# A change to a kernel

A Trainium2 kernel in Tile. Each change is traced through the code before it is run; then its result is given, and at the end why.

## The reference

~~~python
import numpy as np
import jax
import jax.numpy as jnp
def _softmax(x, axis=-1):
    return jax.nn.softmax(x, axis=axis)
def _gelu(x):
    return jax.nn.gelu(x, approximate=True)
def _silu(x):
    return jax.nn.silu(x)
def _sigmoid(x):
    return jax.nn.sigmoid(x)
def _layernorm(x, axis=-1, eps=1e-05):
    m = jnp.mean(x, axis=axis, keepdims=True)
    v = jnp.var(x, axis=axis, keepdims=True)
    return (x - m) / jnp.sqrt(v + eps)
def _scatter_add(tgt, idx, src, axis=0):
    return tgt.at[idx].add(src)
def _segment_sum(src, seg, n):
    return jax.ops.segment_sum(src, seg, n)
kernel_name = 'mk_macaron_d1_jaxref_r4_c5503c'
def setup_inputs(seed: int=0):
    np.random.seed(seed)
    _w = jnp.asarray
    def _L0_attn_setup():
        import jax, jax.numpy as jnp
        import numpy as np
        from jax import lax
        BLOCK_LEN = 128
        NEG_INF = -1000000000.0
        key = jax.random.key(seed)
        ks = jax.random.split(key, 8)
        N, L, Dm = (2, 2048, 1024)
        W, H, dh = (256, 16, 64)
        s = lambda fan: 1.0 / np.sqrt(fan)
        return {'inputs': jax.random.normal(ks[0], (N, L, Dm), jnp.float32), 'conv_w': jax.random.normal(ks[1], (3, Dm, 3 * W), jnp.float32) * s(3 * Dm), 'conv_b': jnp.zeros((3 * W,), jnp.float32), 'wq': jax.random.normal(ks[2], (W, H, dh), jnp.float32) * s(W), 'bq': jnp.zeros((H, dh), jnp.float32), 'wk': jax.random.normal(ks[3], (W, H, dh), jnp.float32) * s(W), 'bk': jnp.zeros((H, dh), jnp.float32), 'wv': jax.random.normal(ks[4], (W, H, dh), jnp.float32) * s(W), 'bv': jnp.zeros((H, dh), jnp.float32), 'wo': jax.random.normal(ks[5], (H, dh, W), jnp.float32) * s(H * dh), 'bo': jnp.zeros((W,), jnp.float32), 'proj_w': jax.random.normal(ks[6], (W, Dm), jnp.float32) * s(W), 'proj_b': jnp.zeros((Dm,), jnp.float32)}
    _L0_attn_in = _L0_attn_setup()
    def _L0_ffn_setup():
        import jax, jax.numpy as jnp
        import numpy as np
        @jax.custom_vjp
        def ste_sign(w):
            return jnp.sign(w)
        def _ste_fwd(w):
            return (jnp.sign(w), w)
        def _ste_bwd(w, g):
            mask = ((w > -1) & (w < 1)).astype(g.dtype)
            return (g * mask,)
        ste_sign.defvjp(_ste_fwd, _ste_bwd)
        key = jax.random.key(seed)
        k = jax.random.split(key, 6)
        B, S, H, O, E = (4, 512, 1024, 1024, 8)
        return {'x': jax.random.normal(k[0], (B, S, H), dtype=jnp.float32), 'weight': jax.random.normal(k[1], (O, H), dtype=jnp.float32) * 0.02, 'bias': jax.random.normal(k[2], (O,), dtype=jnp.float32) * 0.02, 'gate_w': jax.random.normal(k[3], (E, H), dtype=jnp.float32) * 0.02, 'in_channel_scale': jax.random.normal(k[4], (E, H), dtype=jnp.float32), 'out_channel_scale': jax.random.normal(k[5], (E, O), dtype=jnp.float32)}
    _L0_ffn_in = _L0_ffn_setup()
    _d = {'L0_attn_inputs': _L0_attn_in['inputs'], 'L0_attn_conv_w': _L0_attn_in['conv_w'], 'L0_attn_conv_b': _L0_attn_in['conv_b'], 'L0_attn_wq': _L0_attn_in['wq'], 'L0_attn_bq': _L0_attn_in['bq'], 'L0_attn_wk': _L0_attn_in['wk'], 'L0_attn_bk': _L0_attn_in['bk'], 'L0_attn_wv': _L0_attn_in['wv'], 'L0_attn_bv': _L0_attn_in['bv'], 'L0_attn_wo': _L0_attn_in['wo'], 'L0_attn_bo': _L0_attn_in['bo'], 'L0_attn_proj_w': _L0_attn_in['proj_w'], 'L0_attn_proj_b': _L0_attn_in['proj_b'], 'L0_ffn_weight': _L0_ffn_in['weight'], 'L0_ffn_bias': _L0_ffn_in['bias'], 'L0_ffn_gate_w': _L0_ffn_in['gate_w'], 'L0_ffn_in_channel_scale': _L0_ffn_in['in_channel_scale'], 'L0_ffn_out_channel_scale': _L0_ffn_in['out_channel_scale']}
    _x0 = _d['L0_attn_inputs']
    _d['L0_attn_inputs'] = jax.random.normal(jax.random.fold_in(jax.random.key(seed), 1), (1, 2048, 1024), dtype=_x0.dtype)
    del _x0
    return _d
def reference(L0_attn_inputs, L0_attn_conv_w, L0_attn_conv_b, L0_attn_wq, L0_attn_bq, L0_attn_wk, L0_attn_bk, L0_attn_wv, L0_attn_bv, L0_attn_wo, L0_attn_bo, L0_attn_proj_w, L0_attn_proj_b, L0_ffn_weight, L0_ffn_bias, L0_ffn_gate_w, L0_ffn_in_channel_scale, L0_ffn_out_channel_scale):
    def _L0_attn_ref(inputs, conv_w, conv_b, wq, bq, wk, bk, wv, bv, wo, bo, proj_w, proj_b):
        import jax, jax.numpy as jnp
        import numpy as np
        from jax import lax
        BLOCK_LEN = 128
        NEG_INF = -1000000000.0
        N, L, Dm = inputs.shape
        x = lax.conv_general_dilated(inputs, conv_w, window_strides=(1,), padding='SAME', dimension_numbers=('NWC', 'WIO', 'NWC')) + conv_b
        q, k, v = jnp.split(x, 3, axis=-1)
        W_ = q.shape[-1]
        nb = L // BLOCK_LEN
        q = q.reshape(N * nb, BLOCK_LEN, W_)
        k = k.reshape(N * nb, BLOCK_LEN, W_)
        v = v.reshape(N * nb, BLOCK_LEN, W_)
        dh = wq.shape[-1]
        qh = jnp.einsum('btd,dhe->bthe', q, wq) + bq
        kh = jnp.einsum('btd,dhe->bthe', k, wk) + bk
        vh = jnp.einsum('btd,dhe->bthe', v, wv) + bv
        scale = 1.0 / jnp.sqrt(jnp.asarray(dh, qh.dtype))
        scores = jnp.einsum('bqhe,bkhe->bhqk', qh * scale, kh)
        causal = jnp.tril(jnp.ones((BLOCK_LEN, BLOCK_LEN), bool))
        scores = jnp.where(causal, scores, NEG_INF)
        p = jax.nn.softmax(scores, axis=-1)
        o = jnp.einsum('bhqk,bkhe->bqhe', p, vh)
        o = jnp.einsum('bqhe,hed->bqd', o, wo) + bo
        o = o.reshape(N, L, W_)
        return o @ proj_w + proj_b
    def _L0_ffn_ref(x, weight, bias, gate_w, in_channel_scale, out_channel_scale):
        import jax, jax.numpy as jnp
        import numpy as np
        @jax.custom_vjp
        def ste_sign(w):
            return jnp.sign(w)
        def _ste_fwd(w):
            return (jnp.sign(w), w)
        def _ste_bwd(w, g):
            mask = ((w > -1) & (w < 1)).astype(g.dtype)
            return (g * mask,)
        ste_sign.defvjp(_ste_fwd, _ste_bwd)
        B, S, H = x.shape
        xf = x.reshape(-1, H)
        router_logits = xf @ gate_w.T
        routing = jax.nn.softmax(router_logits.astype(jnp.float32), axis=1).astype(x.dtype)
        in_scale = routing @ in_channel_scale
        out_scale = routing @ out_channel_scale
        wb = ste_sign(weight)
        out = xf * in_scale @ wb.T * out_scale + bias
        return out.reshape(B, S, -1)
    x = L0_attn_inputs
    x = x + 0.5 * _L0_ffn_ref(_layernorm(x, axis=-1), L0_ffn_weight, L0_ffn_bias, L0_ffn_gate_w, L0_ffn_in_channel_scale, L0_ffn_out_channel_scale)
    x = x + _L0_attn_ref(_layernorm(x, axis=-1), L0_attn_conv_w, L0_attn_conv_b, L0_attn_wq, L0_attn_bq, L0_attn_wk, L0_attn_bk, L0_attn_wv, L0_attn_bv, L0_attn_wo, L0_attn_bo, L0_attn_proj_w, L0_attn_proj_b)
    x = x + 0.5 * _L0_ffn_ref(_layernorm(x, axis=-1), L0_ffn_weight, L0_ffn_bias, L0_ffn_gate_w, L0_ffn_in_channel_scale, L0_ffn_out_channel_scale)
    return x
_drawn_inputs = setup_inputs
def setup_inputs(seed=0):
    import zlib
    import numpy as np
    out = dict(_drawn_inputs(seed))
    spreads = {'L0_attn_conv_b': (0.0, 0.1),
     'L0_attn_bq': (0.0, 0.8),
     'L0_attn_bk': (0.0, 0.8),
     'L0_attn_bv': (0.0, 0.1),
     'L0_attn_bo': (0.0, 0.1),
     'L0_attn_proj_b': (0.0, 0.1)}
    factors = {'L0_ffn_bias': 8.0}
    for name, (base, spread) in spreads.items():
        noise = np.random.default_rng([zlib.crc32(name.encode()), seed]).standard_normal(out[name].shape)
        drawn = base * np.exp(spread * noise) if base else spread * noise
        out[name] = jnp.asarray(drawn.astype(out[name].dtype))
    for name, factor in factors.items():
        out[name] = (out[name] * factor).astype(out[name].dtype)
    return out
~~~

## The kernel

This version passes the check below.

~~~python
from contextlib import ExitStack
import concourse.bass as bass
import concourse.tile as tile
from concourse import mybir
from concourse.bass import ds, ts
from concourse.masks import make_identity
from concourse._compat import with_exitstack
F32 = mybir.dt.float32
F32R = mybir.dt.float32r
DRAM = bass.MemoryType.DRAM
AF = mybir.ActivationFunctionType
ALU = mybir.AluOpType
AX = mybir.AxisListType
PSUM = bass.MemoryType.PSUM
P = 128
NB = 512
EPS = 1e-5
NEG_INF = -1.0e9
@with_exitstack
def kernel_body(
    ctx: ExitStack,
    tc: tile.TileContext,
    x: bass.AP,
    conv_w: bass.AP,
    conv_b: bass.AP,
    wq: bass.AP,
    bq: bass.AP,
    wk: bass.AP,
    bk: bass.AP,
    wv: bass.AP,
    bv: bass.AP,
    wo: bass.AP,
    bo: bass.AP,
    proj_w: bass.AP,
    proj_b: bass.AP,
    weight_t: bass.AP,
    bias: bass.AP,
    gate_t: bass.AP,
    ics: bass.AP,
    ocs: bass.AP,
    out: bass.AP,
):
    nc = tc.nc
    T, D = x.shape
    E = ics.shape[0]
    W, HE = wq.shape
    DH = 64
    NT = T // P
    DC = D // P
    NW = conv_w.shape[0]
    WC = W // P
    NHP = HE // P
    NG = T // NB
    BPG = NB // P
    NH2 = D // NB
    QC = 32
    QSCALE = 1.0 / (DH**0.5)
    def pool(stack, name, bufs, **kw):
        return stack.enter_context(tc.tile_pool(name=name, bufs=bufs, reuse_waits="tile", **kw))
    const = pool(ctx, "const", 1)
    spill = pool(ctx, "spill", 1, space=DRAM)
    small = pool(ctx, "small", 4)
    banks = {n: pool(ctx, f"ps_{n}", 2, space=PSUM) for n in ("mm", "acc", "tr", "sm")}
    def bank(kind, shape, name):
        return banks[kind].tile(shape, F32, name=name, tag=kind)
    fw = pool(ctx, "fw", 1)
    sw = fw.tile([P, DC, D], F32R, name="sw")
    tables = fw.tile([P, NB], F32R, name="tables")
    assert NH2 == 2 and 16 * E == P
    hbias = fw.tile([P, D], F32, name="hbias")
    b1 = ctx.enter_context(ExitStack())
    cwp = pool(b1, "cwp", 6)
    up = pool(b1, "up", 1)
    vp05 = pool(b1, "vp05", 1)
    tf = b1.enter_context(ExitStack())
    xlp = pool(tf, "xlp", 2, side="right")
    vsp = pool(tf, "vsp", 1, side="right")
    ring = b1.enter_context(ExitStack())
    xring = pool(ring, "xring", 7, side="right")
    xwp = pool(ring, "xwp", 3, side="right")
    xnp = pool(ring, "xnp", 2, side="right")
    x1 = {}
    def load_x(t):
        x1[t] = xring.tile([P, D], F32, name=f"x1_{t}", tag="x1")
        nc.sync.dma_start(out=x1[t], in_=x[ts(t, P), :])
    def pin(ins):
        tc.keep_in_program_order(ins)
    ident = const.tile([P, P], F32, name="ident")
    make_identity(nc, ident)
    nhalf = const.tile([P, 1], F32, name="nhalf")
    nc.gpsimd.memset(nhalf, -0.5)
    gate_sb = const.tile([P, DC, QC], F32, name="gate_sb")
    nc.gpsimd.memset(gate_sb, 0.0)
    halves = const.tile([1, P], F32, name="halves")
    nc.gpsimd.memset(halves, 0.5)
    fold = const.tile([P, E], F32, name="fold")
    lower = const.tile([P, 1], F32, name="lower")
    sides = const.tile([P, 1], F32, name="sides")
    def small_constants():
        nc.vector.tensor_copy(fold, ident[:, 0:E])
        for j in range(1, 4):
            nc.vector.tensor_tensor(fold, fold, ident[:, ds(j * QC, E)], ALU.add)
        half = ident.rearrange("p (g h j) -> p g h j", g=4, h=2)[:, :, 1, :]
        nc.vector.tensor_reduce(lower, half, AX.XY, ALU.add)
        nc.vector.tensor_scalar(sides, lower, -2.0, 1.0, ALU.mult, ALU.add)
    def table_loads(tmp):
        raw = tmp[:, 0, 0:NB]
        for n, src in enumerate((ics, ocs)):
            for h in range(NH2):
                nc.gpsimd.dma_start(
                    out=raw[ts(2 * n + h, QC), :],
                    in_=src[:, ts(h, NB)].unsqueeze(0).broadcast_to([4, E, NB]),
                )
        return raw
    def table_terms(raw, upper):
        nc.vector.tensor_scalar(raw, raw, lower, None, ALU.mult)
        nc.vector.scalar_tensor_tensor(tables, upper.bitcast(F32), sides, raw, ALU.mult, ALU.add)
    conv_b_sb = const.tile([P, NW], F32, name="conv_b_sb")
    bq_sb = const.tile([P, NHP], F32, name="bq_sb")
    bk_sb = const.tile([P, NHP], F32, name="bk_sb")
    bv_sb = const.tile([P, NHP], F32, name="bv_sb")
    bo_sb = const.tile([P, WC], F32, name="bo_sb")
    def normalize(dst, src, name, pinned=False, on_vector=False):
        stats = small.tile([P, NH2, 6], F32, name=f"st_{name}", tag="stats")
        for h in range(NH2):
            ins = nc.vector.bn_stats(out=stats[:, h, :], in_=src[:, ts(h, NB)])
            if pinned:
                pin(ins)
        mv = small.tile([P, 2], F32, name=f"mv_{name}", tag="mv")
        nc.vector.bn_aggr(out=mv, in_=stats)
        rstd = small.tile([P, 1], F32, name=f"rs_{name}", tag="rstd")
        nc.vector.tensor_scalar(rstd, mv[:, 1:2], EPS, None, ALU.add)
        nc.gpsimd.tensor_tensor(rstd, rstd, nhalf, ALU.pow)
        if on_vector:
            nc.vector.tensor_scalar(dst, src, mv[:, 0:1], rstd, ALU.subtract, ALU.mult)
            return
        shift = small.tile([P, 1], F32, name=f"sh_{name}", tag="shift")
        nc.gpsimd.tensor_scalar(shift, mv[:, 0:1], rstd, -1.0, ALU.mult, ALU.mult)
        nc.scalar.activation(dst, src, AF.Identity, bias=shift, scale=rstd)
    class Ffn:
        def __init__(self, name, work, xnp, first, end, row, ahead, after, beside):
            self.name, self.work, self.xnp, self.first, self.end = name, work, xnp, first, end
            self.row, self.ahead, self.after, self.beside = row, ahead, after, beside
            self.xns, self.xnTs, self.lgps, self.routs, self.rTs, self.oscs, self.ys = ({} for _ in range(7))
        def norm(self, t, pinned=False, on_vector=False):
            for n in range(t, min(t + 2, self.end)):
                self.ahead(n)
            self.xns[t] = self.xnp.tile([P, D], F32, name=f"xn_{self.name}_{t}", tag="xn")
            normalize(self.xns[t], self.row(t), f"{self.name}_{t}", pinned, on_vector)
        def add_bias(self, t):
            nc.gpsimd.dma_start(out=self.row(t), in_=hbias, accum_op=ALU.add)
        def transpose(self, t, copy=nc.scalar.copy):
            xn = self.xns.pop(t)
            xnT = self.work.tile([P, DC, P], F32, name=f"xnT_{self.name}_{t}", tag="xnT", bufs=3)
            for h in range(DC // 4):
                tr = bank("tr", [P, 4, P], f"tr_{self.name}_{t}_{h}")
                for c in range(4):
                    nc.tensor.transpose(tr[:, c, :], xn[:, ts(4 * h + c, P)], ident)
                copy(xnT[:, 4 * h : 4 * h + 4, :], tr)
            self.xnTs[t] = xnT
        def gate(self, t):
            xnT = self.xnTs[t]
            lgp = bank("sm", [P, P], f"lgp_{self.name}_{t}")
            for c in range(DC):
                nc.tensor.matmul(
                    lgp[ts(c % 4, QC), :],
                    lhsT=gate_sb[:, c, :],
                    rhs=xnT[:, c, :],
                    start=(c < 4),
                    stop=(c >= DC - 4),
                )
            lgs = small.tile([P, P], F32, name=f"lgs_{self.name}_{t}", tag="lgs", bufs=2)
            nc.scalar.copy(lgs, lgp)
            self.lgps[t] = lgs
        def route(self, t):
            lg = bank("sm", [P, E], f"lg_{self.name}_{t}")
            nc.tensor.matmul(lg, lhsT=self.lgps.pop(t), rhs=fold, start=True, stop=True)
            nmax = small.tile([P, 1], F32, name=f"nm_{self.name}_{t}", tag="nmax")
            nc.vector.tensor_reduce(nmax, lg, AX.X, ALU.max, negate=True)
            rout = small.tile([P, E], F32, name=f"ro_{self.name}_{t}", tag="rout")
            rsum = small.tile([P, 1], F32, name=f"rsum_{self.name}_{t}", tag="rsum")
            nc.scalar.activation(rout, lg, AF.Exp, bias=nmax, accum_out=rsum)
            nc.vector.reciprocal(rsum, rsum)
            rhl = small.tile([P, 8, 2, E], F32R, name=f"rhl_{self.name}_{t}", tag="rhl")
            copies = rout.unsqueeze(1).broadcast_to([P, 8, E])
            nc.vector.tensor_scalar(rhl[:, :, 0, :], copies, rsum, None, ALU.mult)
            nc.vector.scalar_tensor_tensor(
                rhl[:, :, 1, :], copies, rsum, rhl[:, :, 0, :].bitcast(F32), ALU.mult, ALU.subtract
            )
            self.routs[t] = rhl
        def turn(self, t):
            rt = bank("sm", [P, P], f"rt_{self.name}_{t}")
            nc.tensor.transpose(rt, self.routs.pop(t).bitcast(F32).rearrange("p a b e -> p (a b e)"), ident)
            rT = small.tile([P, P], F32R, name=f"rT_{self.name}_{t}", tag="rT", bufs=2)
            nc.vector.tensor_copy(rT, rt)
            self.rTs[t] = rT
        def scale(self, t, copy=nc.scalar.copy):
            xnT, rT = self.xnTs.pop(t), self.rTs[t]
            yhl = self.work.tile([P, 2, DC, P], F32R, name=f"y_{self.name}_{t}", tag="y")
            scs = [bank("tr", [P, 4, P], f"is_{self.name}_{t}_{h}") for h in range(NH2)]
            for c in range(4):
                for h, sc in enumerate(scs):
                    nc.tensor.matmul(
                        sc[:, c, :],
                        lhsT=tables[ts(h, QC), ts(c, P)],
                        rhs=rT[ts(h, QC), :],
                        start=True,
                        stop=True,
                    )
            for h, sc in enumerate(scs):
                y = xnT[:, 4 * h : 4 * h + 4, :]
                nc.vector.tensor_tensor(y, y, sc, ALU.mult)
                yh, yl = (yhl[:, n, 4 * h : 4 * h + 4, :] for n in range(2))
                copy(yh, y)
                nc.gpsimd.tensor_tensor(yl, y, yh.bitcast(F32), ALU.subtract)
            self.ys[t] = yhl
        def out_scale(self, t):
            rT = self.rTs.pop(t)
            osc = self.work.tile([P, D], F32, name=f"os_{self.name}_{t}", tag="osc")
            pos = [bank("acc", [P, NB], f"po_{self.name}_{t}_{h}") for h in range(NH2)]
            for h, po in enumerate(pos):
                rows = ts(NH2 + h, QC)
                nc.tensor.matmul(po, lhsT=rT[rows, :], rhs=tables[rows, :], start=True, stop=True)
            for h, po in enumerate(pos):
                nc.scalar.mul(osc[:, ts(h, NB)], po, 0.5)
            self.oscs[t] = osc
        def main(self, t, *halves, between=None):
            y, osc, xrow = self.ys[t], self.oscs[t], self.row(t)
            pms = {h: bank("mm", [P, NB], f"pm_{self.name}_{t}_{h}") for h in halves}
            for c in range(DC):
                if between and c == DC - 2:
                    between()
                for h, pm in pms.items():
                    for n in range(2):
                        nc.tensor.matmul(
                            pm,
                            lhsT=y[:, n, c, :],
                            rhs=sw[:, c, ts(h, NB)],
                            start=(c == 0 and n == 0),
                            stop=(c == DC - 1 and n == 1),
                        )
            for h, pm in pms.items():
                o, xt = osc[:, ts(h, NB)], xrow[:, ts(h, NB)]
                nc.vector.tensor_tensor(pm, pm, o, ALU.mult)
                nc.vector.tensor_tensor(xt, xt, pm, ALU.add)
            if NH2 - 1 in pms:
                del self.ys[t], self.oscs[t]
        def fill(self):
            a = self.first
            return [
                lambda: (self.norm(a), self.add_bias(a), self.norm(a + 1, True), self.add_bias(a + 1)),
                lambda: self.on(self.transpose, a),
                lambda: self.on(self.gate, a),
                lambda: (self.on(self.route, a), self.on(self.transpose, a + 1)),
                lambda: (self.on(self.turn, a), self.on(self.gate, a + 1)),
                lambda: (self.on(self.scale, a), self.on(self.out_scale, a)),
                lambda: (self.on(self.route, a + 1), self.norm(a + 2, True), self.add_bias(a + 2)),
                lambda: (self.on(self.transpose, a + 2), self.on(self.turn, a + 1)),
                lambda: (self.on(self.gate, a + 2), self.norm(a + 3, True), self.add_bias(a + 3)),
            ]
        def on(self, stage, t, *more):
            if self.first <= t < self.end:
                stage(t, *more)
        def run(self):
            for t in range(self.first, self.end):
                self.on(self.norm, t + 4, t == self.first)
                self.on(self.add_bias, t + 4)
                if t + 1 not in self.ys:
                    self.on(self.scale, t + 1)
                self.on(self.route, t + 2)
                begun = t not in self.ys
                if not begun:
                    self.main(t, 0)
                self.on(self.transpose, t + 3)
                self.on(self.out_scale, t + 1)
                if not begun:
                    self.main(t, 1)
                self.on(self.turn, t + 2)
                self.on(self.gate, t + 3)
                self.on(self.after, t - 1)
                self.beside(t)
    NK = 6
    SCALES = (1.0 / 4, -1.0 / 6, -1.0 / 6, 1.0 / 24, 1.0 / 24, 1.0)
    HALVES = 2
    TH = T // HALVES
    NQ = TH // 4
    QT = P // 4
    TPH = NT // HALVES
    ROW = QT + 1
    LEFT, RIGHT = 3 * ROW - 1, QT
    win_dram = [spill.tile([P, DC, 4 * ROW], F32, name=f"win_{t}") for t in range(NT)]
    v_dram = [spill.tile([P, NK, TPH, DC * QT], F32, name=f"v_{half}") for half in range(HALVES)]
    x2, xws, xls, V = {}, {}, {}, {}
    def next_x(t):
        if t not in x1:
            load_x(t)
    def window(t):
        if t not in xws:
            xws[t] = xwp.tile([P, DC, 4 * ROW], F32, name=f"xw_{t}", tag="xw")
            nc.gpsimd.memset(xws[t][:, :, 2 * ROW - 1 :: 2 * ROW], 0.0)
            if t == 0:
                nc.gpsimd.memset(xws[t][:, :, LEFT : LEFT + 1], 0.0)
            if t == NT - 1:
                nc.gpsimd.memset(xws[t][:, :, RIGHT : RIGHT + 1], 0.0)
        return xws[t]
    def norm_transpose(t):
        xn = xnp.tile([P, D], F32, name=f"x2n_{t}", tag="xn")
        x2[t] = spill.tile([P, D], F32, name=f"x2_{t}")
        nc.sync.dma_start(out=x2[t], in_=x1[t])
        normalize(xn, x1.pop(t), f"x2_{t}")
        xw = window(t)
        for h in range(DC // 4):
            tr = bank("acc", [P, 4, P], f"tr2_{t}_{h}")
            for c in range(4):
                nc.tensor.transpose(tr[:, c, :], xn[:, ts(4 * h + c, P)], ident)
            rows4 = xw[:, 4 * h : 4 * h + 4, :].rearrange("p c (k q) -> p c k q", q=ROW)
            nc.scalar.copy(rows4[:, :, :, 0:QT], tr.rearrange("p c (q k) -> p c k q", k=4))
        if t > 0:
            nc.gpsimd.tensor_copy(xws[t - 1][:, :, RIGHT : RIGHT + 1], xw[:, :, 0:1])
            nc.sync.dma_start(out=win_dram[t - 1], in_=xws.pop(t - 1))
        if t + 1 < NT:
            nc.gpsimd.tensor_copy(window(t + 1)[:, :, LEFT : LEFT + 1], xw[:, :, LEFT + QT : LEFT + ROW])
        else:
            nc.sync.dma_start(out=win_dram[t], in_=xws.pop(t))
    def load_window(t):
        xls[t] = xlp.tile([P, DC, 4 * ROW], F32, name=f"xl_{t}", tag="xl")
        nc.sync.dma_start(out=xls[t], in_=win_dram[t])
    def transform(n):
        t, second = divmod(n, 2)
        if not second:
            vs = vsp.tile([P, NK, DC, QT], F32, name=f"vs_{t}", tag="vs")
            xls[t] = xls[t], vs
        xl, vs = xls[t]
        d = [xl[:, :, ds(at, QT)] for at in (LEFT, 0, ROW, 2 * ROW, LEFT + 1, 1)]
        v = [vs[:, k, :, :] for k in range(NK)]
        tmp = vsp.tile([P, DC, QT], F32, name=f"vt_{n}", tag="vt")
        if not second:
            nc.vector.scalar_tensor_tensor(v[1], d[2], -4.0, d[4], ALU.mult, ALU.add)
            nc.vector.scalar_tensor_tensor(tmp, d[1], -4.0, d[3], ALU.mult, ALU.add)
            nc.vector.tensor_tensor(v[2], v[1], tmp, ALU.subtract)
            nc.vector.tensor_tensor(v[1], v[1], tmp, ALU.add)
            nc.vector.tensor_tensor(v[3], d[4], d[2], ALU.subtract)
            nc.vector.tensor_tensor(v[0], d[0], d[2], ALU.subtract)
        else:
            nc.vector.scalar_tensor_tensor(v[0], v[0], 4.0, v[3], ALU.mult, ALU.add)
            nc.vector.tensor_tensor(tmp, d[3], d[1], ALU.subtract)
            nc.vector.scalar_tensor_tensor(v[4], tmp, -2.0, v[3], ALU.mult, ALU.add)
            nc.vector.scalar_tensor_tensor(v[3], tmp, 2.0, v[3], ALU.mult, ALU.add)
            nc.vector.tensor_tensor(v[5], d[5], d[3], ALU.subtract)
            nc.vector.scalar_tensor_tensor(v[5], tmp, -4.0, v[5], ALU.mult, ALU.add)
            nc.sync.dma_start(
                out=v_dram[t // TPH][:, :, t % TPH, :], in_=vs.rearrange("p k c q -> p k (c q)")
            )
    def beside(t):
        for n in range(2 * TPH):
            if t == 4 + n * 11 // (2 * TPH):
                transform(n)
        for n in range(TPH):
            if t + 1 == 4 + 2 * n * 11 // (2 * TPH):
                load_window(n)
        if t == NT - 3:
            load_g(0, 0)
            load_g(0, 1)
        if t == NT - 2:
            load_v(0, vp05, (0, 5))
    def load_v(half, vp, ks):
        for k in ks:
            V[half, k] = vp.tile([P, TPH, DC, QT], F32, name=f"v_{half}_{k}", tag=f"v{k}")
            nc.sync.dma_start(out=V[half, k].rearrange("p t c q -> p t (c q)"), in_=v_dram[half][:, k])
    gs, us = {}, {}
    def load_g(half, w):
        for j in range(3):
            gs[half, w, j] = cwp.tile([P, DC, P], F32, name=f"g_{half}_{w}_{j}", tag="cw")
            nc.sync.dma_start(out=gs[half, w, j], in_=conv_w[w, :, j])
    qkv_dram = [[spill.tile([P, TH], F32, name=f"qkv_{half}_{w}") for w in range(NW)] for half in range(HALVES)]
    def taps(half, w, ks):
        g = [gs[half, w, j] for j in range(3)]
        u = us.setdefault((half, w), {})
        for k in ks:
            u[k] = up.tile([P, DC, P], F32, name=f"u_{half}_{w}_{k}", tag=f"u{k}")
        su = up.tile([P, DC, P], F32, name=f"su_{half}_{w}_{ks[0]}", tag="su")
        if ks[0] == 1:
            pin(nc.vector.tensor_tensor(su, g[0], g[2], ALU.add))
            nc.vector.tensor_tensor(u[1], su, g[1], ALU.add)
            nc.vector.tensor_tensor(u[2], su, g[1], ALU.subtract)
        else:
            nc.vector.scalar_tensor_tensor(su, g[2], 4.0, g[0], ALU.mult, ALU.add)
            nc.vector.scalar_tensor_tensor(u[3], g[1], 2.0, su, ALU.mult, ALU.add)
            nc.vector.scalar_tensor_tensor(u[4], g[1], -2.0, su, ALU.mult, ALU.add)
    PAIRS = ((0, 5), (1, 2), (3, 4))
    def conv(half, mp):
        order = [(w, i) for w in range(NW) for i in range(len(PAIRS))]
        if half == 0:
            order.insert(1, order.pop(len(PAIRS)))
        ms = {}
        for at, (w, i) in enumerate(order):
            m = ms.setdefault(w, {})
            acc = bank("mm" if at % 2 == 0 else "acc", [P, 2, NQ], f"cv_{half}_{w}_{i}")
            for n, k in enumerate(PAIRS[i]):
                uk = gs[half, w, 0 if k == 0 else 2] if i == 0 else us[half, w][k]
                for c in range(DC):
                    nc.tensor.matmul(
                        acc[:, n, :].rearrange("p (t q) -> p t q", q=QT),
                        lhsT=uk[:, c, :],
                        rhs=V[half, k][:, :, c, :],
                        start=(c == 0),
                        stop=(c == DC - 1),
                    )
            for n, k in enumerate(PAIRS[i]):
                m[k] = mp.tile([P, NQ], F32, name=f"m_{half}_{w}_{k}", tag=f"m{k}", bufs=2 if i == 0 else 1)
                if k == 1:
                    nc.scalar.activation(
                        m[k], acc[:, n, :], AF.Identity, bias=conv_b_sb[:, w : w + 1], scale=SCALES[k]
                    )
                else:
                    nc.scalar.mul(m[k], acc[:, n, :], SCALES[k])
            if i == len(PAIRS) - 1:
                if half + 1 < HALVES or w + 2 < NW:
                    load_g(half + (w + 2) // NW, (w + 2) % NW)
                ahead = divmod(half * NW + w + 1, NW)
                if ahead[0] < HALVES:
                    taps(*ahead, (1, 2))
                y = mp.tile([P, NQ, 4], F32, name=f"y4_{half}_{w}", tag="y4")
                pp, rr = (mp.tile([P, NQ], F32, name=f"c_{half}_{w}_{n}", tag=f"c{n}", bufs=1) for n in range(2))
                qq, ss = m[2], m[4]
                nc.vector.tensor_tensor(pp, m[1], m[2], ALU.add)
                nc.vector.tensor_tensor(qq, m[1], m[2], ALU.subtract)
                nc.vector.tensor_tensor(rr, m[3], m[4], ALU.add)
                nc.vector.tensor_tensor(ss, m[3], m[4], ALU.subtract)
                nc.vector.tensor_tensor(m[0], m[0], pp, ALU.add)
                nc.vector.tensor_tensor(y[:, :, 0], m[0], rr, ALU.add)
                nc.vector.scalar_tensor_tensor(y[:, :, 1], ss, 2.0, qq, ALU.mult, ALU.add)
                nc.vector.scalar_tensor_tensor(y[:, :, 2], rr, 4.0, pp, ALU.mult, ALU.add)
                nc.vector.tensor_tensor(m[5], m[5], qq, ALU.add)
                nc.vector.scalar_tensor_tensor(y[:, :, 3], ss, 8.0, m[5], ALU.mult, ALU.add)
                nc.sync.dma_start(out=qkv_dram[half][w], in_=y.rearrange("p q j -> p (q j)"))
                if ahead[0] < HALVES:
                    taps(*ahead, (3, 4))
            if half == 0 and at < 2 * TPH:
                transform(2 * TPH + at)
                if at % 2 == 0 and at + 2 < 2 * TPH:
                    load_window(TPH + at // 2 + 1)
    def begin(ffn, work):
        raws = {}
        def load_raw(c):
            raws[c] = cwp.tile([P, D], F32, name=f"raw_{c}", tag="cw")
            nc.sync.dma_start(out=raws[c], in_=weight_t[ts(c, P), :])
        def sign(*chunks):
            for c in chunks:
                nc.scalar.activation(sw[:, c, :], raws[c], AF.Sign)
        tmp = work.tile([P, 2, D], F32, name="tables_raw", tag="y")
        upper = work.tile([P, 2, D], F32R, name="tables_upper", tag="y")[:, 0, 0:NB]
        rows = work.tile([P, D], F32, name="gate_rows", tag="osc")[0:DC, :]
        brow = work.tile([P, D], F32, name="bias_row", tag="osc")[0:1, :]
        nc.scalar.dma_start(out=rows, in_=gate_t.rearrange("(c p) e -> c (p e)", p=P))
        nc.scalar.dma_start(out=brow, in_=bias)
        load_x(0)
        load_x(1)
        for c in range(6):
            load_raw(c)
        load_x(2)
        raw = table_loads(tmp)
        small_constants()
        gt = bank("sm", [P, E, DC], "gt")
        for e in range(E):
            nc.tensor.transpose(gt[:, e, :], rows.rearrange("c (p e) -> c e p", e=E)[:, e, :], ident[0:DC, 0:DC])
        nc.scalar.copy(gate_sb[:, :, 0:E], gt.rearrange("p e c -> p c e"))
        ffn.norm(0)
        ffn.norm(1, on_vector=True)
        ffn.transpose(0)
        ffn.transpose(1, nc.vector.tensor_copy)
        for h in range(NH2):
            hb = bank("acc", [P, NB], f"hb_{h}")
            nc.tensor.matmul(hb, lhsT=halves, rhs=brow[:, ts(h, NB)], start=True, stop=True)
            nc.vector.tensor_copy(hbias[:, ts(h, NB)], hb)
        ffn.add_bias(0)
        ffn.add_bias(1)
        ffn.gate(0)
        nc.scalar.copy(upper, raw)
        ffn.route(0)
        table_terms(raw, upper)
        ffn.gate(1)
        sign(0)
        load_raw(6)
        ffn.turn(0)
        ffn.route(1)
        sign(1)
        load_raw(7)
        load_x(3)
        ffn.scale(0)
        ffn.turn(1)
        sign(2, 3)
        ffn.scale(1, nc.vector.tensor_copy)
        sign(4, 5)
        ffn.norm(2, on_vector=True)
        ffn.add_bias(2)
        sign(6)
        ffn.out_scale(0)
        sign(7)
        def third():
            ffn.transpose(2, nc.vector.tensor_copy)
            ffn.norm(3, on_vector=True)
            ffn.add_bias(3)
        ffn.main(0, 0, 1, between=third)
        ffn.gate(2)
    with ExitStack() as ph:
        work = pool(ph, "work1", 2, side="right")
        ffn = Ffn("f1", work, xnp, 0, NT, lambda t: x1[t], next_x, norm_transpose, beside)
        with tc.manual_schedule():
            begin(ffn, work)
        for dst, src in ((conv_b_sb, conv_b), (bq_sb, bq), (bk_sb, bk), (bv_sb, bv), (bo_sb, bo)):
            tc.keep_in_program_order(nc.gpsimd.dma_start(out=dst, in_=src))
        ffn.run()
    vp14 = pool(b1, "vp14", 1)
    load_v(0, vp14, (1, 2, 3, 4))
    taps(0, 0, (1, 2))
    norm_transpose(NT - 1)
    load_window(TPH)
    taps(0, 0, (3, 4))
    ring.close()
    mp = pool(b1, "mp", 2)
    conv(0, mp)
    tf.close()
    load_v(1, vp05, (0, 5))
    load_v(1, vp14, (1, 2, 3, 4))
    b2 = ctx.enter_context(ExitStack())
    aw = pool(b2, "aw", 1, side="right")
    qkvp = pool(b2, "qkvp", 2, side="right")
    qkvs = {}
    def load_qkv(g):
        qkvs[g] = qkvp.tile([P, NW, NB], F32, name=f"qkv_{g}", tag="qkv")
        half, at = divmod(g * NB, TH)
        for w in range(NW):
            nc.sync.dma_start(out=qkvs[g][:, w, :], in_=qkv_dram[half][w][:, ds(at, NB)])
    def load_rows(pl, w_dram, name, n):
        w_sb = pl.tile([P, w_dram.shape[0] // P, n], F32, name=name)
        pin(nc.sync.dma_start(out=w_sb, in_=w_dram.rearrange("(c p) n -> p c n", p=P)))
        return w_sb
    load_qkv(0)
    wv_sb, wq_sb, wk_sb = (load_rows(aw, a, n, HE) for a, n in ((wv, "wv_sb"), (wq, "wq_sb"), (wk, "wk_sb")))
    conv(1, mp)
    b1.close()
    b3 = ctx.enter_context(ExitStack())
    f2 = ctx.enter_context(ExitStack())
    rring = pool(b3, "rring", 8)
    rows, x3 = {}, {}
    def load_rows2(t):
        if t in rows:
            return
        rows[t] = rring.tile([P, D], F32, name=f"xf_{t}", tag="x")
        nc.sync.dma_start(out=rows[t], in_=x3[t])
    def store(t):
        nc.sync.dma_start(out=out[ts(t, P), :], in_=rows.pop(t))
    with ExitStack() as ph:
        ow = pool(ph, "ow", 1)
        ap2 = pool(ph, "ap2", 2)
        ap4 = pool(ph, "ap4", 4)
        load_qkv(1)
        wo_sb, pw_sb = load_rows(ow, wo, "wo_sb", W), load_rows(ow, proj_w, "pw_sb", D)
        projb_sb = ow.tile([P, D], F32, name="projb_sb")
        nc.sync.dma_start(out=projb_sb, in_=proj_b.broadcast_to([P, D]))
        PPV = NB // P
        steps = [(g, hp) for g in range(NG) for hp in range(NHP)]
        vhs, qks, prs, pTs, oTs, accs = {}, {}, {}, {}, {}, {}
        def stage_qkv(g, hp):
            if hp == 0 and g > 0 and g + 1 < NG:
                load_qkv(g + 1)
            if hp == 1:
                for t in range(g * BPG, (g + 1) * BPG):
                    rows[t] = rring.tile([P, D], F32, name=f"xr_{t}", tag="x")
                    nc.sync.dma_start(out=rows[t], in_=x2[t])
            if 3 <= hp < 3 + BPG:
                xt = rows[g * BPG + hp - 3]
                pin(nc.gpsimd.tensor_tensor(xt, xt, projb_sb, ALU.add))
            if hp % PPV == 0:
                half = hp // PPV
                vh = ap2.tile([P, BPG, NB], F32, name=f"vh_{g}_{half}", tag="vh")
                for b in range(BPG):
                    pv = bank("mm", [P, NB], f"pv_{g}_{half}_{b}")
                    for c in range(WC):
                        nc.tensor.matmul(
                            pv,
                            lhsT=qkvs[g][:, 2 * WC + c, ts(b, P)],
                            rhs=wv_sb[:, c, ts(half, NB)],
                            start=(c == 0),
                            stop=(c == WC - 1),
                        )
                    if b % 2 == 0:
                        nc.scalar.copy(vh[:, b, :], pv)
                    else:
                        nc.vector.tensor_copy(vh[:, b, :], pv)
                vhs[g, half] = vh
            got = []
            for n, (w_sb, first) in enumerate(((wq_sb, 0), (wk_sb, WC))):
                pq = bank("mm", [P, NB], f"pq_{g}_{hp}_{n}")
                for c in range(WC):
                    nc.tensor.matmul(
                        pq,
                        lhsT=w_sb[:, c, ts(hp, P)],
                        rhs=qkvs[g][:, first + c, :],
                        start=(c == 0),
                        stop=(c == WC - 1),
                    )
                h = ap2.tile([P, NB], F32, name=f"qk_{g}_{hp}_{n}", tag=f"qk{n}")
                if n == 0:
                    nc.vector.tensor_scalar(h, pq, bq_sb[:, hp : hp + 1], QSCALE, ALU.add, ALU.mult)
                else:
                    nc.vector.tensor_scalar(h, pq, bk_sb[:, hp : hp + 1], None, ALU.add)
                got.append(h)
            qks[g, hp] = got
        def stage_softmax(g, hp):
            qh, kh = qks.pop((g, hp))
            sc = [bank("tr", [P, BPG, P], f"sc_{g}_{hp}_{j}") for j in range(2)]
            for b in range(BPG):
                for j in range(2):
                    nc.tensor.matmul(
                        sc[j][:, b, :],
                        lhsT=qh[ts(j, DH), ts(b, P)],
                        rhs=kh[ts(j, DH), ts(b, P)],
                        start=True,
                        stop=True,
                    )
            prs[g, hp] = []
            for j in range(2):
                p = ap4.tile([P, BPG, P], F32, name=f"p_{g}_{hp}_{j}", tag="p")
                nc.scalar.copy(p, sc[j])
                nc.gpsimd.affine_select(
                    out=p,
                    in_=p,
                    pattern=[[0, BPG], [-1, P]],
                    compare_op=ALU.is_ge,
                    fill=NEG_INF,
                    base=0,
                    channel_multiplier=1,
                )
                nmax = small.tile([P, BPG], F32, name=f"anm_{g}_{hp}_{j}", tag="anmax")
                nc.vector.tensor_reduce(nmax, p, AX.X, ALU.max, negate=True)
                asum = small.tile([P, BPG], F32, name=f"asum_{g}_{hp}_{j}", tag="asum")
                for b in range(BPG):
                    nc.scalar.activation(
                        p[:, b, :],
                        p[:, b, :],
                        AF.Exp,
                        bias=nmax[:, b : b + 1],
                        accum_out=asum[:, b : b + 1],
                    )
                nc.vector.reciprocal(asum, asum)
                nc.vector.tensor_tensor(p, p, asum.unsqueeze(2).broadcast_to([P, BPG, P]), ALU.mult)
                prs[g, hp].append(p)
        def stage_transpose(g, hp):
            pTs[g, hp] = []
            for j, p in enumerate(prs.pop((g, hp))):
                pt = bank("sm", [P, BPG, P], f"pt_{g}_{hp}_{j}")
                for b in range(BPG):
                    nc.tensor.transpose(pt[:, b, :], p[:, b, :], ident)
                pT = ap4.tile([P, BPG, P], F32, name=f"pT_{g}_{hp}_{j}", tag="pT")
                if j == 0:
                    nc.scalar.copy(pT, pt)
                else:
                    nc.vector.tensor_copy(pT, pt)
                pTs[g, hp].append(pT)
        def stage_values(g, hp):
            pT, vh = pTs.pop((g, hp)), vhs[g, hp // PPV]
            po = bank("sm", [P, BPG, P], f"ao_{g}_{hp}")
            for b in range(BPG):
                for j in range(2):
                    nc.tensor.matmul(
                        po[ts(j, DH), b, :],
                        lhsT=vh[:, b, ds((hp % PPV) * P + j * DH, DH)],
                        rhs=pT[j][:, b, :],
                        start=True,
                        stop=True,
                    )
            oT = ap2.tile([P, BPG, P], F32, name=f"oT_{g}_{hp}", tag="oT")
            nc.vector.tensor_scalar(oT, po, bv_sb[:, hp : hp + 1], None, ALU.add)
            oTs[g, hp] = oT
        def stage_wo(g, hp):
            oT = oTs.pop((g, hp)).rearrange("p b q -> p (b q)")
            if hp == 0:
                accs[g] = [bank("acc", [P, NB], f"acc_{g}_{m}") for m in range(WC)]
            for m in range(WC):
                nc.tensor.matmul(
                    accs[g][m],
                    lhsT=wo_sb[:, hp, ts(m, P)],
                    rhs=oT,
                    start=(hp == 0),
                    stop=(hp == NHP - 1),
                )
            if hp == NHP - 1:
                o2T = ap2.tile([P, WC, NB], F32, name=f"o2T_{g}", tag="o2T", bufs=1)
                for m in range(WC):
                    nc.scalar.activation(o2T[:, m, :], accs[g][m], AF.Identity, bias=bo_sb[:, m : m + 1])
                accs[g] = o2T
        def stage_proj(g):
            o2T = accs.pop(g)
            for b in range(BPG):
                for h in range(NH2):
                    pp = bank("mm", [P, NB], f"pp_{g}_{b}_{h}")
                    for m in range(WC):
                        nc.tensor.matmul(
                            pp,
                            lhsT=o2T[:, m, ts(b, P)],
                            rhs=pw_sb[:, m, ts(h, NB)],
                            start=(m == 0),
                            stop=(m == WC - 1),
                        )
                    xt = rows[g * BPG + b][:, ts(h, NB)]
                    nc.vector.tensor_tensor(xt, pp, xt, ALU.add)
                t = g * BPG + b
                x3[t] = spill.tile([P, D], F32, name=f"x3_{t}")
                nc.sync.dma_start(out=x3[t], in_=rows.pop(t))
        stages = (stage_qkv, stage_softmax, stage_transpose, stage_values, stage_wo)
        ended, parts = None, []
        for i in range(len(steps) + len(stages)):
            for n, stage in enumerate(stages):
                if 0 <= i - n < len(steps):
                    stage(*steps[i - n])
                if n == 0 and i == len(steps) - 1:
                    b2.close()
                    work = pool(f2, "work2", 2, side="right")
                    ffn = Ffn("f2", work, work, 0, NT, lambda t: rows[t], load_rows2, store, lambda t: None)
                    parts = ffn.fill()
                if n == 1 and ended is not None:
                    stage_proj(ended)
                    ended = None
                if n in (1, 3) and i >= len(steps) and parts:
                    parts.pop(0)()
            last = i - (len(stages) - 1)
            if 0 <= last < len(steps) and steps[last][1] == NHP - 1:
                ended = steps[last][0]
    for part in parts:
        part()
    ffn.run()
    store(NT - 1)
    f2.close()
    b3.close()
def kernel(**inputs):
    import numpy as _np
    import concourse.bacc as _bacc
    import concourse.tile as _tile
    from concourse import mybir as _mybir
    from concourse.bass_utils import run_bass_kernel_spmd as _run
    i = {
        n.replace("L0_attn_", "").replace("L0_ffn_", ""): _np.asarray(v) for n, v in inputs.items()
    }
    def columns(b):
        return b.reshape(-1, P).T
    d, w3 = i["conv_w"].shape[1:]
    w = i["wq"].shape[0]
    laid = {
        "x": i["inputs"].reshape(-1, d),
        "conv_w": i["conv_w"].reshape(3, d // P, P, w3 // P, P).transpose(3, 2, 0, 1, 4),
        "conv_b": columns(i["conv_b"]),
        "wq": i["wq"].reshape(w, -1),
        "bq": columns(i["bq"]),
        "wk": i["wk"].reshape(w, -1),
        "bk": columns(i["bk"]),
        "wv": i["wv"].reshape(w, -1),
        "bv": columns(i["bv"]),
        "wo": i["wo"].reshape(-1, w),
        "bo": columns(i["bo"]),
        "proj_w": i["proj_w"],
        "proj_b": i["proj_b"].reshape(1, d),
        "weight_t": i["weight"].T,
        "bias": i["bias"].reshape(1, d),
        "gate_t": i["gate_w"].T,
        "ics": i["in_channel_scale"],
        "ocs": i["out_channel_scale"],
    }
    nc = _bacc.Bacc("TRN2", target_bir_lowering=False, num_devices=1)
    arrays, args = {}, []
    for name, a in laid.items():
        a = _np.ascontiguousarray(a)
        arrays[f"in_{name}_dram"] = a
        args.append(
            nc.dram_tensor(f"in_{name}_dram", a.shape, _mybir.dt.from_np(a.dtype), kind="ExternalInput").ap()
        )
    args.append(nc.dram_tensor("out_0_dram", laid["x"].shape, _mybir.dt.float32, kind="ExternalOutput").ap())
    with _tile.TileContext(nc) as tc:
        kernel_body(tc, *args)
    r = _run(nc, [arrays], core_ids=[0])
    return r.results[0]["out_0_dram"].reshape(i["inputs"].shape)
~~~

## The check

Each version is built for the chip and then run in the instruction-level simulator with its race detector on. The run must end, and the outputs must be finite and agree with the reference within bounds. A version can fail by a data race, a semaphore race, a deadlock, NaN or inf, wrong values, a read of memory that it has not written, or a refusal by the build. The simulator fills memory that was never written with NaN and refuses most reads of bytes that still belong to an earlier tile. Tile gives a tile its slot at its first write; tiles of one tag take their slots in the order in which the code first writes them, while other ready work may be reordered; a deadlock over slots is found when the kernel is built.

## Change 1, to the kernel above

~~~diff
--- before.py
+++ after.py
@@ -138,9 +138,9 @@
         nc.gpsimd.tensor_scalar(shift, mv[:, 0:1], rstd, -1.0, ALU.mult, ALU.mult)
         nc.scalar.activation(dst, src, AF.Identity, bias=shift, scale=rstd)
     class Ffn:
-        def __init__(self, name, work, xnp, first, end, row, ahead, after, beside):
+        def __init__(self, name, work, xnp, first, end, row, ahead, after, between, beside):
             self.name, self.work, self.xnp, self.first, self.end = name, work, xnp, first, end
-            self.row, self.ahead, self.after, self.beside = row, ahead, after, beside
+            self.row, self.ahead, self.after, self.between, self.beside = row, ahead, after, between, beside
             self.xns, self.xnTs, self.lgps, self.routs, self.rTs, self.oscs, self.ys = ({} for _ in range(7))
         def norm(self, t, pinned=False, on_vector=False):
             for n in range(t, min(t + 2, self.end)):
@@ -194,7 +194,7 @@
             rT = small.tile([P, P], F32R, name=f"rT_{self.name}_{t}", tag="rT", bufs=2)
             nc.vector.tensor_copy(rT, rt)
             self.rTs[t] = rT
-        def scale(self, t, copy=nc.scalar.copy):
+        def scale(self, t, copy=nc.scalar.copy, out=False):
             xnT, rT = self.xnTs.pop(t), self.rTs[t]
             yhl = self.work.tile([P, 2, DC, P], F32R, name=f"y_{self.name}_{t}", tag="y")
             scs = [bank("tr", [P, 4, P], f"is_{self.name}_{t}_{h}") for h in range(NH2)]
@@ -207,6 +207,8 @@
                         start=True,
                         stop=True,
                     )
+            if out:
+                self.out_scale(t)
             for h, sc in enumerate(scs):
                 y = xnT[:, 4 * h : 4 * h + 4, :]
                 nc.vector.tensor_tensor(y, y, sc, ALU.mult)
@@ -224,11 +226,11 @@
             for h, po in enumerate(pos):
                 nc.scalar.mul(osc[:, ts(h, NB)], po, 0.5)
             self.oscs[t] = osc
-        def main(self, t, *halves, between=None):
+        def main(self, t, *halves, between=None, at=DC - 2):
             y, osc, xrow = self.ys[t], self.oscs[t], self.row(t)
             pms = {h: bank("mm", [P, NB], f"pm_{self.name}_{t}_{h}") for h in halves}
             for c in range(DC):
-                if between and c == DC - 2:
+                if between and c == at:
                     between()
                 for h, pm in pms.items():
                     for n in range(2):
@@ -253,30 +255,34 @@
                 lambda: self.on(self.gate, a),
                 lambda: (self.on(self.route, a), self.on(self.transpose, a + 1)),
                 lambda: (self.on(self.turn, a), self.on(self.gate, a + 1)),
-                lambda: (self.on(self.scale, a), self.on(self.out_scale, a)),
+                lambda: self.scale(a, out=True),
                 lambda: (self.on(self.route, a + 1), self.norm(a + 2, True), self.add_bias(a + 2)),
                 lambda: (self.on(self.transpose, a + 2), self.on(self.turn, a + 1)),
-                lambda: (self.on(self.gate, a + 2), self.norm(a + 3, True), self.add_bias(a + 3)),
+                lambda: (self.norm(a + 3, True), self.add_bias(a + 3)),
             ]
         def on(self, stage, t, *more):
             if self.first <= t < self.end:
                 stage(t, *more)
         def run(self):
             for t in range(self.first, self.end):
+                self.on(self.gate, t + 2)
+                if t + 1 in self.ys:
+                    self.out_scale(t + 1)
+                elif t + 1 < self.end:
+                    self.scale(t + 1, out=True)
+                route = lambda: self.on(self.route, t + 2)
+                begun = t not in self.ys
+                if begun:
+                    route()
+                else:
+                    self.main(t, 0, between=route, at=DC // 2)
+                self.on(self.transpose, t + 3)
+                self.on(self.between, t - 2)
+                self.on(self.turn, t + 2)
                 self.on(self.norm, t + 4, t == self.first)
                 self.on(self.add_bias, t + 4)
-                if t + 1 not in self.ys:
-                    self.on(self.scale, t + 1)
-                self.on(self.route, t + 2)
-                begun = t not in self.ys
-                if not begun:
-                    self.main(t, 0)
-                self.on(self.transpose, t + 3)
-                self.on(self.out_scale, t + 1)
                 if not begun:
                     self.main(t, 1)
-                self.on(self.turn, t + 2)
-                self.on(self.gate, t + 3)
                 self.on(self.after, t - 1)
                 self.beside(t)
     NK = 6
@@ -290,7 +296,7 @@
     LEFT, RIGHT = 3 * ROW - 1, QT
     win_dram = [spill.tile([P, DC, 4 * ROW], F32, name=f"win_{t}") for t in range(NT)]
     v_dram = [spill.tile([P, NK, TPH, DC * QT], F32, name=f"v_{half}") for half in range(HALVES)]
-    x2, xws, xls, V = {}, {}, {}, {}
+    x2, x2ns, xws, xls, V = {}, {}, {}, {}, {}
     def next_x(t):
         if t not in x1:
             load_x(t)
@@ -303,12 +309,13 @@
             if t == NT - 1:
                 nc.gpsimd.memset(xws[t][:, :, RIGHT : RIGHT + 1], 0.0)
         return xws[t]
-    def norm_transpose(t):
-        xn = xnp.tile([P, D], F32, name=f"x2n_{t}", tag="xn")
+    def norm_x2(t):
+        xn = x2ns[t] = xnp.tile([P, D], F32, name=f"x2n_{t}", tag="xn")
         x2[t] = spill.tile([P, D], F32, name=f"x2_{t}")
         nc.sync.dma_start(out=x2[t], in_=x1[t])
         normalize(xn, x1.pop(t), f"x2_{t}")
-        xw = window(t)
+    def transpose_x2(t):
+        xn, xw = x2ns.pop(t), window(t)
         for h in range(DC // 4):
             tr = bank("acc", [P, 4, P], f"tr2_{t}_{h}")
             for c in range(4):
@@ -353,15 +360,15 @@
             )
     def beside(t):
         for n in range(2 * TPH):
-            if t == 4 + n * 11 // (2 * TPH):
+            if t == 5 + n * 11 // (2 * TPH):
                 transform(n)
         for n in range(TPH):
-            if t + 1 == 4 + 2 * n * 11 // (2 * TPH):
+            if t == 4 + 2 * n * 11 // (2 * TPH):
                 load_window(n)
         if t == NT - 3:
             load_g(0, 0)
             load_g(0, 1)
-        if t == NT - 2:
+        if t == NT - 1:
             load_v(0, vp05, (0, 5))
     def load_v(half, vp, ks):
         for k in ks:
@@ -502,10 +509,9 @@
             ffn.norm(3, on_vector=True)
             ffn.add_bias(3)
         ffn.main(0, 0, 1, between=third)
-        ffn.gate(2)
     with ExitStack() as ph:
         work = pool(ph, "work1", 2, side="right")
-        ffn = Ffn("f1", work, xnp, 0, NT, lambda t: x1[t], next_x, norm_transpose, beside)
+        ffn = Ffn("f1", work, xnp, 0, NT, lambda t: x1[t], next_x, norm_x2, transpose_x2, beside)
         with tc.manual_schedule():
             begin(ffn, work)
         for dst, src in ((conv_b_sb, conv_b), (bq_sb, bq), (bk_sb, bk), (bv_sb, bv), (bo_sb, bo)):
@@ -514,7 +520,9 @@
     vp14 = pool(b1, "vp14", 1)
     load_v(0, vp14, (1, 2, 3, 4))
     taps(0, 0, (1, 2))
-    norm_transpose(NT - 1)
+    norm_x2(NT - 1)
+    transpose_x2(NT - 2)
+    transpose_x2(NT - 1)
     load_window(TPH)
     taps(0, 0, (3, 4))
     ring.close()
@@ -718,7 +726,7 @@
                 if n == 0 and i == len(steps) - 1:
                     b2.close()
                     work = pool(f2, "work2", 2, side="right")
-                    ffn = Ffn("f2", work, work, 0, NT, lambda t: rows[t], load_rows2, store, lambda t: None)
+                    ffn = Ffn("f2", work, work, 0, NT, lambda t: rows[t], load_rows2, store, lambda t: None, lambda t: None)
                     parts = ffn.fill()
                 if n == 1 and ended is not None:
                     stage_proj(ended)
~~~

### Trace

1. Hunks in order.
 - `Ffn.__init__` gains `between` before `beside`.
 - `scale` gains `out`. When it is set, `out_scale(t)` is called after the `is_` matmuls and before the multiplies (tags `osc`, PSUM `acc`).
 - `main` gains `at`, default `DC - 2`.
 - `fill` merges scale and out_scale, and drops `gate(a + 2)`.
 - `run` is reordered: gate(t+2), out_scale or scale(t+1), main(t,0) with route inside, transpose(t+3), between(t-2), turn(t+2), norm(t+4), add_bias(t+4), main(t,1), after(t-1), beside(t).
 - `norm_transpose` splits into `norm_x2` and `transpose_x2`, linked by dict `x2ns`.
 - `beside` shifts its trips by one.
 - `begin` loses `gate(2)`.
 - The f1 and f2 constructors and the tail after `ffn.run()` change to match.

2. Constructors. f1 passes `next_x, norm_x2, transpose_x2, beside`, which bind to ahead, after, between, beside. f2 passes `load_rows2, store, lambda t: None, lambda t: None`, also four. The arities match.

3. Is each value made before it is taken in f1's `run`? NT = 16.
 - t=0: gate(2) reads `xnTs[2]`, made by `third`. `ys` holds 1 (scale(1) in `begin`), so out_scale(1) runs and `rTs[1]` is still there. `ys[0]` was deleted by `main(0, 0, 1)`, so `begun` is true and route(2) runs directly. Then transpose(3) from `xns[3]`, turn(2), norm(4).
 - t=1: gate(3), scale(2, out=True) with `rTs[2]` from turn(2), main(1,0) with route(3) at c=4, transpose(4), turn(3), norm(5), main(1,1), norm_x2(0).
 - t=7: gate(9) reads the transpose of trip 6; scale(8) reads turn(8) of trip 6; main(7) reads y and osc of trip 6.
 - t=15: gate(17) is filtered by `on`; `elif t + 1 < self.end` is false; main(15) uses trip 14's y. `route` is filtered.
 The late-bound `t` in the lambda is harmless, since it is called within its own trip. No key is missing.

4. Slots in f1.
 - `xnT`, 3 buffers: scale(t+1) consumes t+1 before transpose(t+3) writes, leaving t+2 and t+3.
 - `y`, 2: y(t+1) is written while y(t) lives; y(t-1) ended in main(t-1,1).
 - `osc`, 2: os(t+1) now comes earlier, before main(t,0), but os(t-1) also ended with main(t-1,1). os_1 takes bias_row's slot, last read by the `hb` matmuls.
 - `rT`, 2: out_scale(t+1) pops before turn(t+2).
 - `lgs`, 2: gate and route of one t are in one trip.
 All of these close on program order.

5. Does the longer life of `x2n` exhaust `xnp` (2 slots)? The first writes run xn4, xn5, x2n0, xn6, x2n1, and so on. In trip t, transpose(t+3) frees xn(t+3) and transpose_x2(t-2) frees x2n(t-2), both before xn(t+4) and x2n(t-1) are written. At t=1, xn5 takes xn3's slot and x2n0 takes xn4's, which transpose(4) has just read. After the run x2n14 is live; x2n15 takes the slot of x2n13, transposed at t=15 by `between(13)`. Two slots suffice. Had norm(t+4) stayed ahead of both transposes, two would not suffice in program order.

6. `x1`, 7 buffers: norm(t+4) calls `ahead(t+5)`. Live rows are t-1 to t+5, seven. Row t-2 was released by norm_x2(t-2) in trip t-1, as its DMA to `x2` and its normalize both sit there. `transpose_x2` touches only `x2n`, so the ring is no tighter than before.

7. Windows, 3 buffers: transpose_x2(t) writes t, copies an edge into t-1, stores t-1, then makes t+1. Three are live at most, and `xws.pop(t - 1)` precedes `window(t + 1)`. The tail calls transpose_x2(14), making window(15), then transpose_x2(15), storing 14 and 15. The edge columns are memset in `window` or copied from the neighbour, in the same code as before.

8. Is a `win_dram` tile read before it is written? Trip t runs transpose_x2(t-2), which stores window t-3. Loads come at t = 4 + 22n//16: n=0..7 gives 4, 5, 6, 8, 9, 10, 12, 13. Each n is at most t-3 (tightest n=0 with limit 1, n=1 with limit 2, n=2 with limit 3). All are written earlier. Window 8 and later are loaded after the tail transposes.

9. Transform timing: t = 5 + 11n//16. The first halves (even n) fall at 5, 6, 7, 9, 10, 11, 13, 14, one trip after each load, so `xls` exists. Second halves fall at 5, 7, 8, 9, 11, 12, 13, 15. `xl` has 2 slots: load 2 at trip 6 needs xl0 (done at 5), load 3 at 8 needs xl1 (7), load 4 at 9 needs xl2 (8), load 5 at 10 needs xl3 (9), load 6 at 12 needs xl4 (11), load 7 at 13 needs xl5 (12). Every one closes. Transform(15) lands on t=15, the last trip, so none is dropped.

10. `load_v(0, vp05, (0, 5))` moved to t == NT-1. In `beside` the transform loop comes first, so `v_dram[0]` has all eight columns before the read. Leaving it at NT-2 would have read a missing column; the shift follows the transforms. The four `vp14` loads come after the run.

11. f2 `fill`, nine parts, popped twice per i from i=32. Part 6, `self.scale(a, out=True)`, is reached at i=34, n=3, while `accs[3]` still holds both `acc` banks until stage_wo(3,7) at i=35. Could the `po` matmuls block? They wait for the release, but the wo matmuls do not depend on them and this region is outside `manual_schedule`, so ready work may pass. The call to out_scale stood in the same part before; the y multiplies now written after it need only `tr` banks and xnT, and the following pinned `bn_stats` needs only row 2. No new edge leads from an `acc` waiter to wo, so no cycle forms.

12. f2 `run` at t=0: gate(2) reads xnT_2 from part 8, scale(1, out=True) reads rT_1 from part 8, main(0,0) reads y_0 and osc_0. transpose(3) takes xnT_0's slot, released by scale(0). norm(4, True) is pinned after turn(2), whose inputs are all earlier. `rring` holds rows t-1 to t+5, seven of eight.

13. PSUM. Route inside main uses bank kind `sm` while main's group is open in `mm`; the Trainium skill's PSUM page limits the clear of a starting matmul to its own bank and quadrants, so the open sum is safe. `out_scale` inside `scale` writes `acc` while `tr` banks hold `is_` results; again separate banks. transpose_x2 uses `acc` after out_scale's readers in the same trip. Operands, engines and tile sizes are unchanged, and no SBUF tile is added.

14. Weighing: the riskiest new access is the deferred read of `x2n` through a two-slot pool, closed by `self.on(self.between, t - 2)` standing before norm(t+4) and after(t-1). Next is the window and transform timing, closed by the shifts in `beside`. Arithmetic is the same operations on the same values. The forecast is that the version passes, the small remainder lying in slot waits around the `acc` banks in f2's fill.

Verdict before the run: it passes the check (chance of passing: 91 in 100).

### Result

The version passed the check. It also gave the right result on a Trainium2 chip.

## Why change 1 passed

A near version produced NaN or inf:

~~~text
NonfiniteError: v_0_140 has 32768 nan elements, 12.5%
~~~

From that version to this one:

~~~diff
--- before.py
+++ after.py
@@ -369,5 +369,5 @@
             load_g(0, 0)
             load_g(0, 1)
-        if t == NT - 2:
+        if t == NT - 1:
             load_v(0, vp05, (0, 5))
     def load_v(half, vp, ks):
~~~

The easiest place to break is the spill of the transformed windows. `beside` now runs `transform(n)` at `t == 5 + n * 11 // (2 * TPH)`. With TPH = 8 the last one, n = 15, falls at 5 + 165 // 16 = 15. That call is the second half of window 7, and its DMA writes column 7 of `v_dram[0]`. The kernel is right because `load_v(0, vp05, (0, 5))` now waits for `t == NT - 1`, trip 15, and the transform loop stands before it in `beside`. Before the change, transform 15 fell at trip 14, so `NT - 2` was late enough.

The near version keeps `NT - 2` and so issues the load in the code before column 7 is written. A `V[half, k]` tile has 128 × 8 × 8 × 32 = 262144 elements, and one of its eight columns is 128 × 256 = 32768, which is 12.5%. That is the message's count exactly. The name `v_0_140` fits the spill tile `v_dram[0]`, which the code names `v_0`, with a number appended; the 12.5% is then the share of one `v_dram[0][:, k]` slice, which has the same 262144 elements. The message does not name the column or k.

The deciding rule comes from the code and the check: a read is ordered only behind writes already in the program, and memory never written holds NaN. The windows themselves are safe: load n comes at `4 + 2 * n * 11 // (2 * TPH)`, when windows up to t - 3 are stored.

The trace in hindsight. The forecast was right. Step 10 decided it: `v_dram[0]` has all eight columns before the read, and leaving the load at `NT-2` "would have read a missing column". The near run confirms that. Step 9's trips recount correctly, ending with transform 14 at trip 14 and transform 15 at trip 15. Step 14 ranked the two-slot `x2n` read above this timing.

The result settles step 11's open doubt about `po` waiting for the `acc` banks, and the two-slot count in step 5. Step 5's remark that an earlier norm(t+4) would not fit is not run, and the scheduler's freedom to reorder ready work leaves it open.

To carry over. When a software pipeline's producer trips are shifted, compute the trip of the last producer and check that every consumer of the whole buffer is issued after it in the code, including those triggered by a fixed trip number.
